# A change to a kernel

A Trainium2 kernel in raw Bass. Each change is traced through the code before it is run; then its result is given, and at the end why.

## The inputs

The reference program's inputs, by name, type and shape:

~~~text
x: float32 [16, 256, 256]
ctx_1024: float32 [16, 256, 256]
mask_BxS2_bf1: bool [16, 256]
mask_BxS2_bk0: bool [16, 256]
L0_xattn_w_q: float32 [256, 256]
L0_xattn_w_k: float32 [256, 64]
L0_xattn_w_v: float32 [256, 64]
L0_xattn_w_out: float32 [256, 256]
L0_ffn_dw_kernel: float32 [256, 1, 3]
L0_ffn_dw_bias: float32 [256]
L0_ffn_pw_w: float32 [256, 256]
L0_ffn_pw_b: float32 [256]
L0_ffn_router_w: float32 [8, 256]
L0_ffn_router_b: float32 [8]
L0_ffn_expert_w: float32 [8, 256, 256]
L0_ffn_expert_b: float32 [8, 256]
L0_ffn_out_w: float32 [256, 256]
L0_ffn_out_b: float32 [256]
L0_ffn_norm_w: float32 [256]
L0_ffn_ff_down_w: float32 [64, 256]
L0_ffn_ff_down_b: float32 [64]
L0_ffn_ff_up_w: float32 [256, 64]
L0_ffn_ff_up_b: float32 [256]
~~~

## The kernel

This version passes the check below. Parts that the changes do not touch are left out, as marked.

~~~python
import math
import numpy as np
import concourse.bass as bass
from concourse import mybir
from contextlib import ExitStack
F32 = mybir.dt.float32
F32R = mybir.dt.float32r
BF16 = mybir.dt.bfloat16
U32 = mybir.dt.uint32
U8 = mybir.dt.uint8
ALU = mybir.AluOpType
ACT = mybir.ActivationFunctionType
AX = mybir.AxisListType
B, T, D = 16, 256, 256
NH, NG, DH = 16, 4, 16
R = NH // NG
P = 128
NT, NK = T // P, D // P
NE, TOPK = 8, 2
HID = D // 4
HALF = DH // 2
LN_EPS, RMS_EPS = 1e-5, 1e-6
Q_TERMS = (0, 0, 1, 1, 0, 2)
K_TERMS = (0, 1, 0, 1, 2, 0)
MASK_ROW = len(Q_TERMS) * DH
MAX_ROW = MASK_ROW + 1
S_ROWS = MASK_ROW + 1
MAX_TERMS = 2
ST_ROWS = MAX_ROW + MAX_TERMS
MASKED = -float(2.0 ** 100)
W_SIZES = (("q", NK * D), ("out", NK * D), ("pw", NK * D), ("router", NK * NE), ("moe_out", NK * D),
# ... lines 32 to 36 left out
W_COLS = _at
EARLY = W_AT["q"][1]
MIDDLE = W_AT["experts"][0]
B_EXPERTS, B_MOE_OUT, B_UP, B_ROUTER = 0, NE * D, NE * D + D, NE * D + 2 * D
B_COLS = B_ROUTER + NE
BC_EXPERTS, BC_MOE_OUT, BC_UP, BC_ROUTER = 0, NE * D // P, NE * D // P + D // P, NE * D // P + 2 * D // P
BC_COLS = BC_ROUTER + 1
POOL_CONSTS = 11
WORK_COLS = 2 * NG * 2 * T + 2 * 2 * T + 9 * NT * D + 8 * D + T
CHUNKS = 8
Q_DMAS, K_DMAS = 2 * len(Q_TERMS) + 1, len(K_TERMS) + 1
def rope_tables():
    theta = np.float32(10000.0) ** (-np.arange(0, DH, 2, dtype=np.float32) / np.float32(DH))
    angle = (np.arange(T, dtype=np.float32)[:, None] * theta[None, :].astype(np.float32)).astype(np.float32)
    cos, sin = np.cos(angle).astype(np.float32).T, np.sin(angle).astype(np.float32).T
    scale = np.float32(1.0 / math.sqrt(DH))
    cq, sq = np.repeat(cos, NH, axis=0) * scale, np.repeat(sin, NH, axis=0) * scale
    ck, sk = np.repeat(cos, NG, axis=0), np.repeat(sin, NG, axis=0)
    q = np.stack([cq, cq, sq, -sq], axis=1)
    k = np.stack([np.concatenate([ck, ck]), np.concatenate([sk, -sk])], axis=1)
    return np.ascontiguousarray(q.astype(np.float32)), np.ascontiguousarray(k.astype(np.float32))
def build(nc, a, out):
    ctx = ExitStack()
    def sb(name, shape, dt=F32):
        return ctx.enter_context(nc.sbuf_tensor(name, shape, dt))[:]
    def ps(name, shape, dt=F32):
        return ctx.enter_context(nc.psum_tensor(name, shape, dt))[:]
    def sem(name):
        return ctx.enter_context(nc.semaphore(name))
    with ctx:
        work = sb("work", [P, WORK_COLS])
        carved = [0]
        def carve(*dims):
            n = math.prod(dims)
            view = work[:, carved[0]:carved[0] + n]
            carved[0] += n
            if len(dims) == 1:
                return view
            names = "a b c".split()[:len(dims)]
            return view.rearrange(f"p ({' '.join(names)}) -> p {' '.join(names)}",
                                  **dict(zip(names[1:], dims[1:])))
# ... lines 78 to 95 left out
        pw_b = sb("pw_b", [P, NK])
# ... lines 97 to 111 left out
        key_dram = nc.dram_tensor("key_rows", (B, T), BF16).ap()
        alive_dram = nc.dram_tensor("alive_rows", (B, T), BF16).ap()
# ... lines 114 to 155 left out
        cv_lo = sb("cv_lo", [P, NK, T], F32R)
        sp_ = carve(NK, T)
        u = carve(NK, T)
        u_hi = sb("u_hi", [P, 2, NK, T], F32R)
# ... lines 160 to 165 left out
        top_w = sb("top_w", [P, TOPK, NT])
        hot = sb("hot", [P, NT, 2, NE])
        rw = sb("rw", [P, 2, NT, NE])
        ys = carve(4, 2, D)
        acc = carve(NT, D)
        sq = carve(NT, D)
        ssum = sb("ssum", [P, NT])
        ms3 = sb("ms3", [P, NT])
        rstd3 = sb("rstd3", [P, NT])
        h = carve(NT, D)
        hx = carve(NT, D)
        hT_hi = sb("hT_hi", [P, NK, T], F32R)
        hT_lo = sb("hT_lo", [P, NK, T], F32R)
        cT_hi, cT_lo = hT_hi, hT_lo
        gl = carve(T)
        gl_hi = sb("gl_hi", [P, T], F32R)
        gl_lo = sb("gl_lo", [P, T], F32R)
        y = carve(NT, D)
        sc = [ps(f"sc{n}", [P, 1024]) for n in range(2)]
        e_bank = [ps(f"e{n}", [P, 512]) for n in range(2)]
        g_bank = [ps(f"g{n}", [P, 512]) for n in range(2)]
        names = """w_in wx_in wq_in wk_in small_in mask_in bias_in rope_in pool_const id_ready w_hi_ready w_lo_ready wx_hi_ready wx_lo_ready early_hi early_lo
            const_ready ident_cast bias_zero bias_step bias_rows_in mask_step mask_ready any_mm alive_ready mask_rows_out
            x_in0 x_in1 ctx_in0 ctx_in1 ln1_stats ln1_mv ln1_ve ln1_pow ln1_rstd xn_ready xT_mm xT_hi_ready xT_lo_ready kv_mm q_mm
            rope_q_step rope_k_step q_ready k_ready v_ready t0_ready r1_ready t1_ready t2_ready q_stack_in k_stack_in
            s_mm max_ready m_step m_ready mT_mm mT_ready m_rows_in st_mm exp_ready pv_mm o0_ready o1_ready oT_mm rec_ready on_ready
            onT_mm onT_hi_ready onT_lo_ready att_mm xres_in x1_ready
            ln2_stats ln2_mv ln2_ve ln2_rstd ln2_neg ln2_shift xn2_ready x2T_mm z_ready tap_ready conv_step cv_hi_ready cv_lo_ready pw_mm sp_ready
            u_ready u_hi_ready u_lo_ready rt_mm topv_ready topi_ready topd_ready th_ready rw_step rw_ready
            ex_mm ys_ready comb_step cT_mm cT_hi_ready cT_lo_ready ow_mm sq_ready ms_ready rstd3_ready h_ready hx_ready
            hT_mm hT_hi_ready hT_lo_ready dn_mm gl_ready gl_hi_ready gl_lo_ready up_mm y_ready out_done dve_settled pool_settled""".split()
        S = {n: sem(n) for n in names}
        def wait(eng, name, value):
            if isinstance(value, int) and value <= 0:
                return
            eng.wait_ge(S[name], value)
        def settled(eng, name):
            eng.sem_inc(S[name], 1)
        def live(b):
            return not isinstance(b, int) or 0 <= b < B
        def pipeline(eng, body):
            for b in (-1, 0, 1, 2, 3):
                body(b, b % 2)
            with eng.Fori(4, B - 3, 2) as b:
                body(b, 0)
                body(b + 1, 1)
            for b in (B - 2, B - 1, B, B + 1, B + 2):
                body(b, b % 2)
        def w(part, which):
            lo, hi = W_AT[which]
            return part[:, lo:hi]
        def w_late_k(which):
            lo, hi = W_AT[which]
            return w_late[:, lo - EARLY:hi - EARLY].rearrange("p (k n) -> p k n", k=NK)
        def w_k(part, which):
            return w(part, which).rearrange("p (k n) -> p k n", k=NK)
# ... lines 222 to 224 left out
        def _(sp):
            def load(b, p):
                wait(sp, "xn_ready", 2 * (b - 1))
                sp.dma_start(xin[:, p], a["x_tok"][b]).then_inc(S[f"x_in{p}"], 16)
                wait(sp, "kv_mm", b - 1)
                sp.dma_start(ctxin[:, p], a["ctx_T"][b]).then_inc(S[f"ctx_in{p}"], 16)
# ... lines 231 to 248 left out
            sp.dma_start(bias_c[0:NE, BC_ROUTER:BC_COLS], a["b_router"].rearrange("(p c) -> p c", p=NE)).then_inc(S["bias_in"], 16)
            sp.dma_start(w_late_k("out"), a["w_out"]).then_inc(S["w_in"], 16)
            sp.dma_start(w_late_k("pw"), a["w_pw"]).then_inc(S["w_in"], 16)
            sp.dma_start(w_late_k("router"), a["w_router"]).then_inc(S["w_in"], 16)
            sp.dma_start(w_late_k("moe_out"), a["w_moe_out"]).then_inc(S["w_in"], 16)
            sp.dma_start(w_late_k("down")[:, :, 0:HID], a["w_down"]).then_inc(S["w_in"], 16)
            sp.dma_start(up_late[0:HID], a["w_up"]).then_inc(S["w_in"], 16)
            sp.dma_start(w_late_k("experts"), a["w_experts"]).then_inc(S["wx_in"], 16)
            sp.dma_start(conv_w, a["conv_w"]).then_inc(S["small_in"], 16)
            sp.dma_start(conv_b, a["conv_b"]).then_inc(S["small_in"], 16)
            sp.dma_start(pw_b, a["b_pw"]).then_inc(S["small_in"], 16)
            sp.dma_start(down_b[0:HID], a["b_down"]).then_inc(S["small_in"], 16)
            sp.dma_start(norm_w, a["norm_w"].partition_broadcast(P)).then_inc(S["small_in"], 16)
            sp.wait_ge(S["mask_rows_out"], 32)
            sp.wait_ge(S["const_ready"], 4)
            sp.wait_ge(S["pool_const"], POOL_CONSTS)
            def bias_stack():
                sp.wait_ge(S["bias_step"], 4)
                for n in range(3):
                    for row, col, parts, cols in ((B_EXPERTS, BC_EXPERTS, P, NE * D // P), (B_MOE_OUT, BC_MOE_OUT, P, D // P),
                                                  (B_UP, BC_UP, P, D // P), (B_ROUTER, BC_ROUTER, NE, 1)):
                        sp.dma_start(bias_rows[n:n + 1, row:row + parts * cols],
                                     bias_t[n][0:parts, col:col + cols]).then_inc(S["bias_rows_in"], 16)
            def body(b, p):
# ... lines 273 to 299 left out
                if live(b + 1):
# ... lines 301 to 304 left out
                    for at, t in enumerate(Q_TERMS):
                        for half in range(2):
                            if t == 2 and not (isinstance(n, int) and n == 0):
                                row = at * DH + half * HALF
                                sp.dma_start(q_stack[row:row + HALF, o], qk_t[t][:, half]).then_inc(S["q_stack_in"], 16)
                if isinstance(b, int) and b == -1:
                    bias_stack()
            pipeline(sp, body)
            sp.wait_ge(S["out_done"], 16 * B)
        @block.gpsimd
        def _(pool):
# ... lines 316 to 323 left out
            def const(ins, value):
                ins.then_inc(S["pool_const"], 1)
                pool.wait_ge(S["pool_const"], value)
            g.memset(bias_c, 0.0).then_inc(S["bias_zero"], 1)
            pool.wait_ge(S["bias_zero"], 1)
            const(g.memset(down_b[HID:P], 0.0), 2)
            const(g.memset(w_late_k("down")[:, :, HID:P], 0.0), 3)
            const(g.memset(up_late[HID:P], 0.0), 4)
            const(g.memset(v_aug, 0.0), 5)
# ... lines 333 to 336 left out
            def later_consts():
                const(g.memset(k_stack[MASK_ROW:ST_ROWS], 1.0), 9)
                const(g.memset(bias_rows, 0.0), 10)
                const(g.memset(z, 0.0), 11)
            def ln1_scale(n):
                wait(pool, "ln1_mv", 2 * n + 2)
                wait(pool, "xn_ready", 2 * n)
                settled(pool, "pool_settled")
                g.tensor_scalar(ve1, mv1[:, :, 1], LN_EPS, 1.0, ALU.add, ALU.mult).then_inc(S["ln1_ve"], 1)
                wait(pool, "ln1_ve", n + 1)
                g.tensor_tensor(pw1, ve1, minus_half, ALU.pow).then_inc(S["ln1_pow"], 1)
                if isinstance(n, int) and n == 0:
                    pool.wait_ge(S["alive_ready"], 1)
                wait(pool, "ln1_pow", n + 1)
                g.tensor_tensor(rstd1, pw1, alive_tok[:, bass.ds(n, 1)].rearrange("p o q -> p (o q)"),
                                ALU.mult).then_inc(S["ln1_rstd"], 1)
            def body(b, p):
                o = 1 - p
                Fr, M1, M2 = live(b + 1), live(b - 1), live(b - 2)
                m1, m2, n = b - 1, b - 2, b + 1
                if isinstance(b, int) and b == -1:
                    ln1_scale(0)
                    pool.wait_ge(S["ln1_rstd"], 1)
                    later_consts()
                if Fr:
                    wait(pool, "rope_k_step", 3 * n + 3)
                    wait(pool, "t0_ready", n)
                    wait(pool, "r1_ready", n)
                    if isinstance(b, int) and b == -1:
                        pool.wait_ge(S["const_ready"], 4)
                    g.tensor_tensor(qk[0:64, 2], rk1, rk2, ALU.add).then_inc(S["k_ready"], 1)
                    wait(pool, "rope_q_step", 3 * n + 3)
                    wait(pool, "k_ready", n + 1)
                    g.tensor_tensor(qk[:, 0:2], rq1, rq2, ALU.add).then_inc(S["q_ready"], 1)
                    wait(pool, "t0_ready", n + 1)
                    wait(pool, "t1_ready", n)
                    g.tensor_tensor(qk_r, qk, qk_t[0], ALU.subtract).then_inc(S["r1_ready"], 1)
                if M1:
                    wait(pool, "ln2_ve", m1 + 1)
                    wait(pool, "ln2_mv", 2 * m1 + 2)
                    wait(pool, "xn2_ready", 2 * m1)
                    settled(pool, "pool_settled")
                    g.tensor_scalar(neg2, mv2[:, :, 0], -1.0, None, ALU.mult).then_inc(S["ln2_neg"], 1)
                    g.tensor_tensor(rstd2, ve2, minus_half, ALU.pow).then_inc(S["ln2_rstd"], 1)
                    wait(pool, "ln2_neg", m1 + 1)
                    wait(pool, "ln2_rstd", m1 + 1)
                    g.tensor_tensor(shift2, neg2, rstd2, ALU.mult).then_inc(S["ln2_shift"], 1)
                if M1:
                    wait(pool, "cv_hi_ready", m1 + 1)
                    wait(pool, "pw_mm", m1)
                    g.tensor_tensor(cv_lo, cv, cv_hi.bitcast(F32), ALU.subtract).then_inc(S["cv_lo_ready"], 1)
                if M1:
                    wait(pool, "sp_ready", 2 * m1 + 2)
                    wait(pool, "u_hi_ready", m1)
                    wait(pool, "u_lo_ready", m1)
                    g.tensor_tensor(u, z[:, :, 2:T + 2], sp_, ALU.add).then_inc(S["u_ready"], 1)
                if Fr:
                    wait(pool, "t1_ready", n + 1)
                    wait(pool, "q_stack_in", 16 * Q_DMAS * n)
                    wait(pool, "k_stack_in", 16 * K_DMAS * n)
                    g.tensor_tensor(qk_t[2], qk_r, qk_t[1], ALU.subtract).then_inc(S["t2_ready"], 1)
                if M2:
                    wait(pool, "sq_ready", 2 * m2 + 2)
                    settled(pool, "pool_settled")
                    g.tensor_scalar(ms3, ssum, 1.0 / D, RMS_EPS, ALU.mult, ALU.add).then_inc(S["ms_ready"], 1)
                    wait(pool, "ms_ready", m2 + 1)
                    wait(pool, "h_ready", 2 * m2)
                    g.tensor_tensor(rstd3, ms3, minus_half, ALU.pow).then_inc(S["rstd3_ready"], 1)
                if live(b + 2):
                    ln1_scale(b + 2)
                if M1:
                    wait(pool, "topv_ready", 2 * m1 + 2)
                    g.tensor_tensor(top_d, top_v[:, :, 1], top_v[:, :, 0], ALU.subtract).then_inc(S["topd_ready"], 1)
                    wait(pool, "topi_ready", 2 * m1 + 2)
                    wait(pool, "rw_step", 7 * m1)
                    settled(pool, "pool_settled")
                    g.tensor_copy(top_f, top_i[:, :, 0:TOPK]).then_inc(S["rw_step"], 1)
                if M1:
                    wait(pool, "th_ready", m1 + 1)
                    settled(pool, "pool_settled")
                    g.tensor_scalar(top_w[:, 0], top_th, -0.5, 0.5, ALU.mult, ALU.add).then_inc(S["rw_step"], 1)
                    g.tensor_scalar(top_w[:, 1], top_th, 0.5, 0.5, ALU.mult, ALU.add).then_inc(S["rw_step"], 1)
                    wait(pool, "rw_step", 7 * m1 + 3)
                    wait(pool, "rw_ready", 2 * m1)
                    settled(pool, "pool_settled")
                    for q in range(NT):
                        for k in range(TOPK):
                            g.tensor_scalar(hot[:, q, k], iota8, top_f[:, q, k:k + 1], top_w[:, k, q:q + 1],
                                            ALU.is_equal, ALU.mult).then_inc(S["rw_step"], 1)
                    wait(pool, "rw_step", 7 * m1 + 7)
                    wait(pool, "comb_step", 16 * (m1 - 1))
                    for q in range(NT):
                        g.tensor_tensor(rw[:, o, q], hot[:, q, 0], hot[:, q, 1], ALU.add).then_inc(S["rw_ready"], 1)
                if M2:
                    wait(pool, "h_ready", 2 * m2 + 2)
                    wait(pool, "y_ready", m2)
                    g.tensor_tensor(hx, h, x1[:, p], ALU.add).then_inc(S["hx_ready"], 1)
                    wait(pool, "gl_hi_ready", m2 + 1)
                    wait(pool, "up_mm", m2)
# ... lines 436 to 438 left out
        def _(act):
# ... lines 440 to 445 left out
            def ys_chunk(b, e):
                m = b - 2
                wait(act, "ex_mm", CHUNKS * m + e + 1)
                wait(act, "comb_step", 16 * m + max(0, 4 * ((e - 4) // 2) + 4))
                s.activation(ys[:, e % 4].rearrange("p a d -> p (a d)"), e_bank[e % 2],
                             ACT.Silu).then_inc(S["ys_ready"], 1)
            def exp_chunk(b, c):
                r = c // 2
                wait(act, "st_mm", CHUNKS * b + c + 1)
                wait(act, "pv_mm", 4 * b + r - 1)
                s.activation(probs[:, r % 2, 2 * (c % 2):2 * (c % 2) + 2].rearrange("p g n -> p (g n)"), sc[c % 2],
                             ACT.Exp).then_inc(S["exp_ready"], 1)
            def copy(dst, src, done):
                s.activation(dst, src, ACT.Copy).then_inc(S[done], 1)
            def flat(x):
                return x.rearrange("p k n -> p (k n)")
            def first_hi(n):
                wait(act, "xT_mm", n + 1)
                wait(act, "q_mm", n)
                wait(act, "xT_lo_ready", n)
                copy(flat(xT_hi), g_bank[0], "xT_hi_ready")
            def body(b, p):
                o = 1 - p
                A, Fr, M1, M2 = live(b), live(b + 1), live(b - 1), live(b - 2)
                m1, m2, n = b - 1, b - 2, b + 1
                if isinstance(b, int) and b == -1:
                    first_hi(0)
                if M2:
                    act.preload_act_table(ACT.Silu)
                if M1:
                    wait(act, "onT_mm", m1 + 1)
                    wait(act, "att_mm", m1)
                    wait(act, "onT_lo_ready", m1)
                    copy(flat(onT_hi), g_bank[0], "onT_hi_ready")
                if Fr:
                    wait(act, "q_ready", n + 1)
# ... lines 482 to 495 left out
                if Fr:
                    wait(act, "r1_ready", n + 1)
                    wait(act, "t2_ready", n)
                    copy(flat(qk_t[1]), flat(qk_r), "t1_ready")
                    if isinstance(n, int) and n == 0:
                        for term, ready in ((1, "t1_ready"), (2, "t2_ready")):
                            wait(act, ready, 1)
# ... lines 503 to 508 left out
                if M2:
                    ys_chunk(b, 2)
                if M1:
                    wait(act, "ln2_shift", m1 + 1)
                    wait(act, "x1_ready", m1 + 1)
                    wait(act, "x2T_mm", m1)
                    for q in range(NT):
                        s.activation(xn2[:, q], x1[:, o, q], ACT.Identity, bias=shift2[:, q:q + 1],
                                     scale=rstd2[:, q:q + 1]).then_inc(S["xn2_ready"], 1)
                if M2:
                    for e in range(3, 5):
                        ys_chunk(b, e)
                if M1:
                    wait(act, "x2T_mm", m1 + 1)
                    wait(act, "u_ready", m1)
                    wait(act, "conv_step", 4 * m1)
                    s.activation(z[:, :, 2:T + 2], g_bank[0].rearrange("p (k n) -> p k n", k=NK),
                                 ACT.Copy).then_inc(S["z_ready"], 1)
                    if isinstance(b, int) and b == 1:
                        act.wait_ge(S["small_in"], 80)
                        act.wait_ge(S["wx_lo_ready"], 1)
                    wait(act, "cv_hi_ready", m1)
                    wait(act, "cv_lo_ready", m1)
                    for k in range(NK):
                        s.activation(cv[:, k], g_bank[0][:, k * T:(k + 1) * T], ACT.Identity, scale=conv_w[:, k, 2:3],
                                     bias=conv_b[:, k:k + 1]).then_inc(S["tap_ready"], 1)
                if M2:
                    ys_chunk(b, 5)
                    ys_chunk(b, 6)
                if M1:
                    wait(act, "conv_step", 4 * m1 + 4)
                    wait(act, "pw_mm", m1)
                    wait(act, "cv_lo_ready", m1)
                    copy(flat(cv_hi), flat(cv), "cv_hi_ready")
                if M2:
                    ys_chunk(b, 7)
                if A:
                    wait(act, "mT_mm", b + 1)
                    wait(act, "m_rows_in", 16 * b)
                    copy(mT, g_bank[1].bitcast(BF16)[0:MAX_TERMS * NH, 0:T], "mT_ready")
                    wait(act, "q_stack_in", 16 * Q_DMAS * (b + 1))
                    wait(act, "mT_ready", b + 1)
                    s.dma_start(q_stack[MAX_ROW:MAX_ROW + MAX_TERMS, p], mT).then_inc(S["m_rows_in"], 16)
                if M1:
                    if isinstance(b, int) and b == 1:
                        act.wait_ge(S["small_in"], 80)
                    wait(act, "pw_mm", m1 + 1)
                    for k in range(NK):
                        s.activation(sp_[:, k], g_bank[0][:, k * T:(k + 1) * T], ACT.Silu,
                                     bias=pw_b[:, k:k + 1]).then_inc(S["sp_ready"], 1)
                if A:
                    act.preload_act_table(ACT.Exp)
                    exp_chunk(b, 0)
                    exp_chunk(b, 1)
                if M2:
                    wait(act, "cT_mm", m2 + 1)
                    wait(act, "dn_mm", m2)
                    wait(act, "hT_lo_ready", m2)
                    copy(flat(cT_hi), e_bank[1], "cT_hi_ready")
                if M1:
                    wait(act, "u_ready", m1 + 1)
                    wait(act, "ow_mm", m1 - 1)
                    copy(flat(u_hi[:, o]), flat(u), "u_hi_ready")
                if A:
                    exp_chunk(b, 2)
                    exp_chunk(b, 3)
                if M2:
                    wait(act, "ow_mm", m2 + 1)
                    wait(act, "ms_ready", m2)
                    wait(act, "sq_ready", 2 * m2)
                    for q in range(NT):
                        s.activation(sq[:, q], e_bank[1][:, q * D:(q + 1) * D], ACT.Square,
                                     accum_out=ssum[:, q:q + 1]).then_inc(S["sq_ready"], 1)
                if A:
                    exp_chunk(b, 4)
                    exp_chunk(b, 5)
                if M1:
                    wait(act, "topd_ready", m1 + 1)
                    wait(act, "rw_step", 7 * m1)
                    s.activation(top_th, top_d, ACT.Tanh, scale=0.5).then_inc(S["th_ready"], 1)
                if A:
                    exp_chunk(b, 6)
                    exp_chunk(b, 7)
                if M2:
                    wait(act, "hT_mm", m2 + 1)
                    copy(flat(hT_hi), e_bank[1], "hT_hi_ready")
                if live(b + 2):
                    first_hi(b + 2)
                if isinstance(b, int) and b == -1:
                    act.wait_ge(S["w_in"], 16 * (len(W_SIZES) - 2))
                    copy(w_hi[:, EARLY:MIDDLE], w_late[:, 0:MIDDLE - EARLY], "w_hi_ready")
                    act.wait_ge(S["wx_in"], 16)
                    copy(w_hi[:, MIDDLE:], w_late[:, MIDDLE - EARLY:], "wx_hi_ready")
                if A:
                    wait(act, "pv_mm", 4 * b + 4)
                    wait(act, "oT_mm", 2 * b)
                    copy(o_sb[:, 1], g_bank[1], "o1_ready")
                if M2:
                    act.preload_act_table(ACT.Gelu)
                    wait(act, "dn_mm", m2 + 1)
                    wait(act, "gl_lo_ready", m2)
                    s.activation(gl, e_bank[1][:, 0:T], ACT.Gelu, bias=down_b[:, 0:1]).then_inc(S["gl_ready"], 1)
                    wait(act, "gl_ready", m2 + 1)
                    wait(act, "up_mm", m2)
                    copy(gl_hi, gl, "gl_hi_ready")
            pipeline(act, body)
        @block.vector
        def _(dve):
            v = nc.vector
            v.memset(wk, 0.0).then_inc(S["const_ready"], 1)
            v.memset(ones_f, 1.0).then_inc(S["const_ready"], 1)
            v.memset(zero_c, 0.0).then_inc(S["const_ready"], 1)
            v.memset(qk, 0.0).then_inc(S["const_ready"], 1)
            def link(ins, name, value):
                ins.then_inc(S[name], 1)
                dve.wait_ge(S[name], value)
            def alive():
                dve.wait_ge(S["any_mm"], 1)
                v.tensor_tensor(alive_tok, tok_m, e_bank[0][:, 0:B].unsqueeze(2).to_broadcast([P, B, NT]),
                                ALU.mult).then_inc(S["alive_ready"], 1)
                dve.wait_ge(S["early_hi"], 1)
                v.tensor_tensor(w(w_lo, "q"), w_q, w(w_hi, "q").bitcast(F32), ALU.subtract).then_inc(S["early_lo"], 1)
            def late_biases():
                dve.wait_ge(S["bias_in"], 64)
                link(v.tensor_copy(bias_t[0], bias_c), "bias_step", 1)
                link(v.tensor_tensor(bias_r, bias_c, bias_t[0], ALU.subtract), "bias_step", 2)
                link(v.tensor_copy(bias_t[1], bias_r), "bias_step", 3)
                link(v.tensor_tensor(bias_t[2], bias_r, bias_t[1], ALU.subtract), "bias_step", 4)
            def flat(x):
                return x.rearrange("p k n -> p (k n)")
            def lo_part(dst, src, hi, hi_ready, n, done):
                dve.wait_ge(S[hi_ready], n + 1)
                v.tensor_tensor(flat(dst), src, flat(hi).bitcast(F32), ALU.subtract).then_inc(S[done], 1)
            def maxima(b, c):
                q, g = c // NG, c % NG
                wait(dve, "s_mm", CHUNKS * b + c + 1)
                if c == 0:
                    wait(dve, "m_step", b)
                    wait(dve, "m_ready", b)
                v.tensor_reduce(mx[:, q, R * g:R * g + R], sc[(c + 1) % 2].rearrange("p (r n) -> p r n", r=R),
                                axis=AX.X, op=ALU.max).then_inc(S["max_ready"], 1)
            def combine(b, p, pair):
                m = b - 2
                wait(dve, "ys_ready", CHUNKS * m + 2 * pair + 2)
                if pair == 0:
                    wait(dve, "rw_ready", 2 * m + 2)
                for k in range(2):
                    for q in range(NT):
                        done = 16 * m + 4 * pair + 2 * k + q
                        src = ys[:, (2 * pair + q) % 4, k]
                        weight = rw[:, p, q, 2 * pair + k:2 * pair + k + 1]
                        if pair > 0 or k > 0:
                            wait(dve, "comb_step", 16 * m + max(4 * pair + 2 * k + q - 1, 2))
                            v.scalar_tensor_tensor(acc[:, q], src, weight, acc[:, q], ALU.mult,
                                                   ALU.add).then_inc(S["comb_step"], 1)
            def ln1_stats(n, h):
                wait(dve, f"x_in{h}", 8 * (n - h) + 16)
                wait(dve, "ln1_mv", 2 * n)
                for q in range(NT):
                    v.bn_stats(st1[:, q], xin[:, h, q]).then_inc(S["ln1_stats"], 1)
                wait(dve, "ln1_stats", 2 * n + 2)
                wait(dve, "ln1_ve", n)
                wait(dve, "xn_ready", 2 * n)
                settled(dve, "dve_settled")
                for q in range(NT):
                    v.bn_aggr(mv1[:, q], st1[:, q]).then_inc(S["ln1_mv"], 1)
            def ln1_apply(n, h):
                wait(dve, "ln1_mv", 2 * n + 2)
                wait(dve, "ln1_rstd", n + 1)
                wait(dve, "xT_mm", n)
                for q in range(NT):
                    v.tensor_scalar(xn[:, q], xin[:, h, q], mv1[:, q, 0:1], rstd1[:, q:q + 1], ALU.subtract,
                                    ALU.mult).then_inc(S["xn_ready"], 1)
            ln1_stats(0, 0)
            dve.wait_ge(S["mask_in"], 48)
# ... lines 684 to 688 left out
            def mask_rows():
                v.tensor_copy(qry_m, qry_m8).then_inc(S["mask_step"], 1)
                link(v.tensor_scalar(key_pen, key_m, -1.0, -MASKED, ALU.add, ALU.mult), "mask_step", 6)
                v.tensor_scalar(key_row, key_pen, any_key, None, ALU.mult).then_inc(S["mask_ready"], 1)
                v.tensor_scalar(alive_row, qry_m, any_key, None, ALU.mult).then_inc(S["mask_ready"], 1)
            def rope_k_part(n, o):
                if isinstance(n, int) and n == 0:
# ... lines 696 to 699 left out
                ks = e_bank[0]
                v.tensor_tensor(rk1, ks[0:64, 0:T], rope_k[:, 0], ALU.mult).then_inc(S["rope_k_step"], 1)
                v.tensor_tensor(rk2[32:64], ks[0:32, 0:T], rope_k[0:32, 1], ALU.mult).then_inc(S["rope_k_step"], 1)
                v.tensor_tensor(rk2[0:32], ks[32:64, 0:T], rope_k[32:64, 1], ALU.mult).then_inc(S["rope_k_step"], 1)
                wait(dve, "pv_mm", 4 * (n - 1))
                v.tensor_copy(v_aug[:, o, :, :, 0:DH],
                              ks[:, T:T + NT * NG * DH].rearrange("p (t g d) -> p t g d", t=NT, g=NG)).then_inc(S["v_ready"], 1)
            def rope_q_part(n):
                wait(dve, "q_mm", n + 1)
                wait(dve, "q_ready", n)
                qs = g_bank[1]
                v.tensor_tensor(flat(rq1), qs, flat(rope_q[:, 0:2]), ALU.mult).then_inc(S["rope_q_step"], 1)
                v.tensor_tensor(rq2[:, 1], qs[:, 0:T], rope_q[:, 2], ALU.mult).then_inc(S["rope_q_step"], 1)
                v.tensor_tensor(rq2[:, 0], qs[:, T:2 * T], rope_q[:, 3], ALU.mult).then_inc(S["rope_q_step"], 1)
            def body(b, p):
                o = 1 - p
# ... lines 716 to 718 left out
                if isinstance(b, int) and b == -1:
                    alive()
                    mask_rows()
                    ln1_apply(0, 0)
                    lo_part(xT_lo, g_bank[0], xT_hi, "xT_hi_ready", 0, "xT_lo_ready")
                if Fr:
                    rope_k_part(n, o)
                if M1:
                    wait(dve, "on_ready", 2 * m1)
                    oq = [sc[0][:, q * 512:(q + 1) * 512].rearrange("p (r g d) -> p r g d", r=R, g=NG) for q in range(NT)]
# ... lines 729 to 733 left out
                    for q in range(NT):
                        v.tensor_tensor(on[:, q].rearrange("p (g r d) -> p r g d", g=NG, r=R), oq[q][:, :, :, 0:DH],
                                        rec[:, q].rearrange("p (r g) -> p r g", r=R).unsqueeze(3).to_broadcast([P, R, NG, DH]),
                                        ALU.mult).then_inc(S["on_ready"], 1)
                if Fr:
                    rope_q_part(n)
                if isinstance(b, int) and b == -1:
                    late_biases()
                    dve.wait_ge(S["small_in"], 80)
                if M3:
                    wait(dve, "up_mm", m3 + 1)
                    wait(dve, "hx_ready", m3 + 1)
                    wait(dve, "out_done", 16 * m3)
                    v.tensor_tensor(flat(y), e_bank[1], flat(hx), ALU.add).then_inc(S["y_ready"], 1)
                if A:
                    maxima(b, 0)
                    maxima(b, 1)
                if M1:
                    wait(dve, "att_mm", m1)
                    lo_part(onT_lo, g_bank[0], onT_hi, "onT_hi_ready", m1, "onT_lo_ready")
                if M1:
                    wait(dve, "att_mm", m1 + 1)
                    wait(dve, "xres_in", 16 * (m1 + 1))
                    wait(dve, "hx_ready", m1 - 1)
                    wait(dve, "xn2_ready", 2 * (m1 - 1))
                    v.tensor_tensor(flat(x1[:, o]), g_bank[1], flat(xres), ALU.add).then_inc(S["x1_ready"], 1)
                    wait(dve, "x1_ready", m1 + 1)
                    wait(dve, "ln2_mv", 2 * m1)
                    for q in range(NT):
                        v.bn_stats(st2[:, q], x1[:, o, q]).then_inc(S["ln2_stats"], 1)
                    wait(dve, "ln2_stats", 2 * m1 + 2)
                    wait(dve, "ln2_ve", m1)
                    wait(dve, "ln2_shift", m1)
                    settled(dve, "dve_settled")
                    for q in range(NT):
                        v.bn_aggr(mv2[:, q], st2[:, q]).then_inc(S["ln2_mv"], 1)
                    wait(dve, "ln2_mv", 2 * m1 + 2)
                    wait(dve, "ln2_rstd", m1)
                    v.tensor_scalar(ve2, mv2[:, :, 1], LN_EPS, None, ALU.add).then_inc(S["ln2_ve"], 1)
                if A:
                    maxima(b, 2)
                if M2:
                    combine(b, p, 0)
                if A:
                    maxima(b, 3)
                    maxima(b, 4)
                if M2:
                    combine(b, p, 1)
                if M1:
                    wait(dve, "z_ready", m1 + 1)
                    for tap in (1, 0):
                        for k in range(NK):
                            if tap == 1:
                                wait(dve, "tap_ready", 2 * m1 + k + 1)
                            else:
                                wait(dve, "conv_step", 4 * m1 + k + 1)
                            v.scalar_tensor_tensor(cv[:, k], z[:, k, tap:T + tap], conv_w[:, k, tap:tap + 1], cv[:, k],
                                                   ALU.mult, ALU.add).then_inc(S["conv_step"], 1)
                if A:
                    maxima(b, 5)
                    maxima(b, 6)
                    maxima(b, 7)
                    wait(dve, "max_ready", CHUNKS * (b + 1))
                    wait(dve, "mT_mm", b)
                    link(v.tensor_scalar(mx_t[:, :, 0:NH], mx, -1.0, None, ALU.mult), "m_step", b + 1)
                    v.scalar_tensor_tensor(mx_t[:, :, NH:2 * NH], mx, -1.0, mx_t[:, :, 0:NH], ALU.mult,
                                           ALU.subtract).then_inc(S["m_ready"], 1)
                if M2:
                    combine(b, p, 2)
                    combine(b, p, 3)
                if M2:
                    wait(dve, "dn_mm", m2)
                    lo_part(cT_lo, e_bank[1], cT_hi, "cT_hi_ready", m2, "cT_lo_ready")
                if M1:
                    wait(dve, "u_ready", m1 + 1)
                    lo_part(u_lo[:, o], flat(u), u_hi[:, o], "u_hi_ready", m1, "u_lo_ready")
                if L1:
                    ln1_stats(b + 2, p)
                if isinstance(b, int) and b == 0:
                    dve.wait_ge(S["w_hi_ready"], 1)
                    v.tensor_tensor(w_lo[:, EARLY:MIDDLE], w_late[:, 0:MIDDLE - EARLY],
                                    w_hi[:, EARLY:MIDDLE].bitcast(F32), ALU.subtract).then_inc(S["w_lo_ready"], 1)
                    dve.wait_ge(S["wx_hi_ready"], 1)
                    v.tensor_tensor(w_lo[:, MIDDLE:], w_late[:, MIDDLE - EARLY:],
                                    w_hi[:, MIDDLE:].bitcast(F32), ALU.subtract).then_inc(S["wx_lo_ready"], 1)
                if M2:
                    wait(dve, "rstd3_ready", m2 + 1)
                    wait(dve, "hT_mm", m2)
                    wait(dve, "hx_ready", m2)
                    for q in range(NT):
                        v.scalar_tensor_tensor(h[:, q], e_bank[1][:, q * D:(q + 1) * D], rstd3[:, q:q + 1], norm_w,
                                               ALU.mult, ALU.mult).then_inc(S["h_ready"], 1)
                if M1:
                    wait(dve, "rt_mm", m1 + 1)
                    wait(dve, "topd_ready", m1)
                    settled(dve, "dve_settled")
                    for q in range(NT):
                        v.max(top_v[:, q], g_bank[1][:, q * NE:(q + 1) * NE]).then_inc(S["topv_ready"], 1)
                    wait(dve, "topv_ready", 2 * m1 + 2)
                    wait(dve, "rw_step", 7 * m1)
                    settled(dve, "dve_settled")
                    for q in range(NT):
                        v.max_index(top_i[:, q], top_v[:, q], g_bank[1][:, q * NE:(q + 1) * NE]).then_inc(S["topi_ready"], 1)
                if A:
                    wait(dve, "pv_mm", 4 * b + 2)
                    wait(dve, "oT_mm", 2 * b)
                    v.tensor_copy(o_sb[:, 0], g_bank[0]).then_inc(S["o0_ready"], 1)
                if L1:
                    ln1_apply(b + 2, p)
# ... lines 843 to 845 left out
                if L1:
                    wait(dve, "q_mm", b + 2)
                    lo_part(xT_lo, g_bank[0], xT_hi, "xT_hi_ready", b + 2, "xT_lo_ready")
            pipeline(dve, body)
        @block.tensor
        def _(pe):
# ... lines 852 to 858 left out
            def mm3(dst, l_hi, l_lo, r_hi, r_lo, start, stop):
                t.matmul(dst, l_hi, r_hi, start=start, stop=False)
                t.matmul(dst, l_hi, r_lo, start=False, stop=False)
                return t.matmul(dst, l_lo, r_hi, start=False, stop=stop)
            def bias(dst, at, n, stop=True):
                return t.matmul(dst, ones_b, bias_rows[:, at:at + n], start=False, stop=stop)
            def transposes(dst, src, done):
                for k in range(NK):
                    for q in range(NT):
                        last = t.transpose(dst[:, k * T + q * P:k * T + (q + 1) * P], src[:, q, k * P:(k + 1) * P], ident)
                last.then_inc(S[done], 1)
            def token_major(dst, l_hi, l_lo, which, q):
                for k in range(NK):
                    last = mm3(dst, l_hi[:, k, q * P:(q + 1) * P], l_lo[:, k, q * P:(q + 1) * P],
                               w_k(w_hi, which)[:, k], w_k(w_lo, which)[:, k], k == 0, k == NK - 1)
                return last
            def scores(b, p, c):
                q, g = c // NG, c % NG
                if c == 0:
                    if isinstance(b, int) and b == 0:
                        pe.wait_ge(S["pool_const"], POOL_CONSTS)
                    wait(pe, "exp_ready", CHUNKS * b)
                    wait(pe, "q_stack_in", 16 * Q_DMAS * (b + 1))
                    wait(pe, "k_stack_in", 16 * K_DMAS * (b + 1))
                elif c == 1:
                    wait(pe, "on_ready", 2 * b)
                else:
                    wait(pe, "max_ready", CHUNKS * b + c - 1)
                for r in range(R):
                    last = t.matmul(sc[(c + 1) % 2][:, r * T:(r + 1) * T],
                                    q_stack[0:S_ROWS, p, R * g + r, q * P:(q + 1) * P],
                                    k_stack[0:S_ROWS, p, g], start=True, stop=True)
                last.then_inc(S["s_mm"], 1)
            def scores_T(b, p, r):
                half, kt = r // 2, r % 2
                for j in range(2):
                    c = 2 * r + j
                    if c == 0:
                        wait(pe, "m_rows_in", 16 * (b + 1))
                    elif c >= 2:
                        wait(pe, "exp_ready", CHUNKS * b + c - 1)
                    for i in range(2):
                        g = 2 * j + i
                        last = t.matmul(sc[c % 2][:, i * 512:(i + 1) * 512],
                                        k_stack[0:ST_ROWS, p, g, kt * P:(kt + 1) * P],
                                        q_stack[0:ST_ROWS, p, R * g + 2 * half:R * g + 2 * half + 2],
                                        start=True, stop=True)
                    last.then_inc(S["st_mm"], 1)
            def values(b, p, r):
                half, kt = r // 2, r % 2
                wait(pe, "exp_ready", CHUNKS * b + 2 * r + 2)
                if r == 0:
                    wait(pe, "sp_ready", 2 * b)
                elif r == 2:
                    wait(pe, "topi_ready", 2 * b)
                for g in range(NG):
                    last = t.matmul(g_bank[half][32 * g:32 * g + 32], v_aug[:, p, kt, g], probs[:, r % 2, g],
                                    start=(kt == 0), stop=(kt == NT - 1))
                last.then_inc(S["pv_mm"], 1)
            def experts(b, p, e):
                m = b - 2
                q, ec = e % 2, e // 2
                if e == 0:
                    wait(pe, "ys_ready", CHUNKS * m)
                    if isinstance(b, int) and b == 2:
                        pe.wait_ge(S["wx_lo_ready"], 1)
                    if live(b + 1):
                        wait(pe, "rope_k_step", 3 * b + 6)
                        wait(pe, "v_ready", b + 2)
                elif e == 1:
                    wait(pe, "y_ready", m)
                else:
                    wait(pe, "ys_ready", CHUNKS * m + e - 1)
                for k in range(NK):
                    at = slice(ec * 512, (ec + 1) * 512)
                    mm3(e_bank[e % 2], u_hi[:, p, k, q * P:(q + 1) * P], u_lo[:, p, k, q * P:(q + 1) * P],
                        w_k(w_hi, "experts")[:, k, at], w_k(w_lo, "experts")[:, k, at], k == 0, False)
                bias(e_bank[e % 2], B_EXPERTS + ec * 512, 512).then_inc(S["ex_mm"], 1)
            def keys(n, h):
                wait(pe, f"ctx_in{h}", 8 * (n - h) + 16)
                wait(pe, "v_ready", n)
                wait(pe, "rope_k_step", 3 * n)
                for k in range(NK):
                    t.matmul(e_bank[0][:, 0:T], wk[:, k], ctxin[:, h, k], start=(k == 0), stop=(k == NK - 1))
            def body(b, p):
                o = 1 - p
                A, Fr = live(b), live(b + 1)
                M1, M2, M3 = live(b - 1), live(b - 2), live(b - 3)
                m1, m2, m3, n = b - 1, b - 2, b - 3, b + 1
                if isinstance(b, int) and b == -1:
                    wait(pe, "xn_ready", 2)
                    transposes(g_bank[0], xn, "xT_mm")
                    pe.wait_ge(S["wk_in"], 32)
                    keys(0, 0)
                if Fr:
# ... lines 954 to 958 left out
                    last.then_inc(S["kv_mm"], 1)
                if M1:
                    wait(pe, "o0_ready", m1 + 1)
                    wait(pe, "o1_ready", m1 + 1)
# ... lines 963 to 968 left out
                if Fr:
                    wait(pe, "xT_lo_ready", n + 1)
                    wait(pe, "o1_ready", b)
                    wait(pe, "rope_q_step", 3 * n)
                    if isinstance(n, int) and n == 0:
                        pe.wait_ge(S["early_lo"], 1)
                    for half in range(2):
                        for k in range(NK):
                            at = slice(half * P, (half + 1) * P)
                            last = mm3(g_bank[1][:, half * T:(half + 1) * T], w_k(w_hi, "q")[:, k, at],
                                       w_k(w_lo, "q")[:, k, at], xT_hi[:, k], xT_lo[:, k], k == 0, k == NK - 1)
                    last.then_inc(S["q_mm"], 1)
# ... lines 981 to 1023 left out
                if M1:
                    wait(pe, "xn2_ready", 2 * m1 + 2)
                    transposes(g_bank[0], xn2, "x2T_mm")
                if M2:
# ... lines 1028 to 1045 left out
                if M1:
                    wait(pe, "cv_lo_ready", m1 + 1)
                    wait(pe, "tap_ready", 2 * m1 + 2)
                    for half in range(NK):
                        for k in range(NK):
                            at = slice(half * P, (half + 1) * P)
                            last = mm3(g_bank[0][:, half * T:(half + 1) * T], w_k(w_hi, "pw")[:, k, at],
                                       w_k(w_lo, "pw")[:, k, at], cv_hi[:, k], cv_lo[:, k], k == 0, k == NK - 1)
                    last.then_inc(S["pw_mm"], 1)
                if live(b + 2):
                    if M2:
# ... lines 1057 to 1153 left out
def kernel(**inputs):
    import concourse.bacc as _bacc
    from concourse.bass_utils import run_bass_kernel_spmd as _run
    arrays = layouts(inputs)
    nc = _bacc.Bacc("TRN2", target_bir_lowering=False, num_devices=1)
    args = {k: nc.dram_tensor(f"in_{k}", v.shape, mybir.dt.from_np(v.dtype), kind="ExternalInput").ap()
            for k, v in arrays.items()}
    out = nc.dram_tensor("out_y", (B, P, NT, D), F32, kind="ExternalOutput").ap()
    build(nc, args, out)
    r = _run(nc, [{f"in_{k}": v for k, v in arrays.items()}], core_ids=[0])
    y = r.results[0]["out_y"]
    return np.ascontiguousarray(y.transpose(0, 2, 1, 3).reshape(B, T, D))
~~~

## The check

Each version is built for the chip and then run in the instruction-level simulator with its race detector on. The run must end, and the outputs must be finite and agree with the reference within bounds. A version can fail by a data race, a semaphore race, a deadlock, NaN or inf, wrong values, a read of memory that it has not written, or a refusal by the build. The simulator fills memory that was never written with NaN and refuses most reads of bytes that still belong to an earlier tile. The race detector takes semaphore waits and drains, with what follows from them, as order. Queue order serves between TensorE's matmuls and transposes, except in the row-tile case below; on another engine it does not order a compute instruction's write after an earlier compute instruction's read, whatever the distance. It also counts as data races, when nothing orders them, two engines on one PSUM bank and 32-partition quadrant, reads included; two matmuls from different row tiles of one tiling mode into one bank and quadrant; and two Pool instructions in which different Q7 cores both read or both write the same 16 partitions, the cores being counted from each operand's start partition. A wait on an engine's compute instruction covers its earlier compute instructions. Most reads of SBUF or PSUM bytes last written under another tensor's name are refused, padding included.

## Change 1, to the kernel above

~~~diff
--- before.py
+++ after.py
@@ -190,7 +190,7 @@
             rope_q_step rope_k_step q_ready k_ready v_ready t0_ready r1_ready t1_ready t2_ready q_stack_in k_stack_in
             s_mm max_ready m_step m_ready mT_mm mT_ready m_rows_in st_mm exp_ready pv_mm o0_ready o1_ready oT_mm rec_ready on_ready
             onT_mm onT_hi_ready onT_lo_ready att_mm xres_in x1_ready
-            ln2_stats ln2_mv ln2_ve ln2_rstd ln2_neg ln2_shift xn2_ready x2T_mm z_ready tap_ready conv_step cv_hi_ready cv_lo_ready pw_mm sp_ready
+            ln2_stats ln2_mv ln2_ve ln2_rstd ln2_neg ln2_shift xn2_ready x2T_mm z_ready tap_ready conv_step cv_hi_ready cv_lo_ready pw_mm sp_ready silu_step pw_half
             u_ready u_hi_ready u_lo_ready rt_mm topv_ready topi_ready topd_ready th_ready rw_step rw_ready
             ex_mm ys_ready comb_step cT_mm cT_hi_ready cT_lo_ready ow_mm sq_ready ms_ready rstd3_ready h_ready hx_ready
             hT_mm hT_hi_ready hT_lo_ready dn_mm gl_ready gl_hi_ready gl_lo_ready up_mm y_ready out_done dve_settled pool_settled""".split()
@@ -385,8 +385,13 @@
                     wait(pool, "cv_hi_ready", m1 + 1)
                     wait(pool, "pw_mm", m1)
                     g.tensor_tensor(cv_lo, cv, cv_hi.bitcast(F32), ALU.subtract).then_inc(S["cv_lo_ready"], 1)
-                if M1:
-                    wait(pool, "sp_ready", 2 * m1 + 2)
+                if isinstance(b, int) and b == -1:
+                    pool.wait_ge(S["w_in"], 16 * (len(W_SIZES) - 2))
+                    g.tensor_scalar(w_late_k("pw"), w_late_k("pw"), 0.5, None, ALU.mult).then_inc(S["pw_half"], 1)
+                    pool.wait_ge(S["small_in"], 80)
+                    g.tensor_scalar(pw_b, pw_b, 0.5, None, ALU.mult).then_inc(S["pw_half"], 1)
+                if M1:
+                    wait(pool, "silu_step", 4 * m1 + 4)
                     wait(pool, "u_hi_ready", m1)
                     wait(pool, "u_lo_ready", m1)
                     g.tensor_tensor(u, z[:, :, 2:T + 2], sp_, ALU.add).then_inc(S["u_ready"], 1)
@@ -549,15 +554,15 @@
                     wait(act, "q_stack_in", 16 * Q_DMAS * (b + 1))
                     wait(act, "mT_ready", b + 1)
                     s.dma_start(q_stack[MAX_ROW:MAX_ROW + MAX_TERMS, p], mT).then_inc(S["m_rows_in"], 16)
-                if M1:
-                    if isinstance(b, int) and b == 1:
-                        act.wait_ge(S["small_in"], 80)
+                if A:
+                    act.preload_act_table(ACT.Exp)
+                if M1:
                     wait(act, "pw_mm", m1 + 1)
+                    wait(act, "u_ready", m1)
                     for k in range(NK):
-                        s.activation(sp_[:, k], g_bank[0][:, k * T:(k + 1) * T], ACT.Silu,
+                        s.activation(sp_[:, k], g_bank[0][:, k * T:(k + 1) * T], ACT.Tanh,
                                      bias=pw_b[:, k:k + 1]).then_inc(S["sp_ready"], 1)
                 if A:
-                    act.preload_act_table(ACT.Exp)
                     exp_chunk(b, 0)
                     exp_chunk(b, 1)
                 if M2:
@@ -596,6 +601,7 @@
                     first_hi(b + 2)
                 if isinstance(b, int) and b == -1:
                     act.wait_ge(S["w_in"], 16 * (len(W_SIZES) - 2))
+                    act.wait_ge(S["pw_half"], 2)
                     copy(w_hi[:, EARLY:MIDDLE], w_late[:, 0:MIDDLE - EARLY], "w_hi_ready")
                     act.wait_ge(S["wx_in"], 16)
                     copy(w_hi[:, MIDDLE:], w_late[:, MIDDLE - EARLY:], "wx_hi_ready")
@@ -801,6 +807,17 @@
                 if M2:
                     combine(b, p, 2)
                     combine(b, p, 3)
+                if M1:
+                    if isinstance(b, int) and b == 1:
+                        dve.wait_ge(S["pw_half"], 2)
+                    for op in (ALU.mult, ALU.add):
+                        for k in range(NK):
+                            if op == ALU.mult:
+                                wait(dve, "sp_ready", 2 * m1 + k + 1)
+                            else:
+                                wait(dve, "silu_step", 4 * m1 + k + 1)
+                            v.scalar_tensor_tensor(sp_[:, k], g_bank[0][:, k * T:(k + 1) * T], pw_b[:, k:k + 1], sp_[:, k],
+                                                   ALU.add, op).then_inc(S["silu_step"], 1)
                 if M2:
                     wait(dve, "dn_mm", m2)
                     lo_part(cT_lo, e_bank[1], cT_hi, "cT_hi_ready", m2, "cT_lo_ready")
@@ -908,7 +925,7 @@
                 half, kt = r // 2, r % 2
                 wait(pe, "exp_ready", CHUNKS * b + 2 * r + 2)
                 if r == 0:
-                    wait(pe, "sp_ready", 2 * b)
+                    wait(pe, "silu_step", 4 * b)
                 elif r == 2:
                     wait(pe, "topi_ready", 2 * b)
                 for g in range(NG):
~~~

### Trace

1. The diff, hunk by hunk.
   - Names: two new semaphores, `silu_step` and `pw_half`.
   - Pool: at b == -1, two in-place `tensor_scalar` halvings, of `w_late_k("pw")` and `pw_b`, each raising `pw_half`. The wait before `u` moves from `sp_ready` to `silu_step` at 4*m1 + 4.
   - ACT, first hunk: the Exp table preload moves ahead of the pw activation. `Silu` becomes `Tanh`. The `small_in` wait goes and a `u_ready` wait comes. It touches `sp_` and `g_bank[0]`.
   - ACT, second hunk: `pw_half` >= 2 before the `w_hi` copy.
   - DVE: four `scalar_tensor_tensor` per batch, reading `g_bank[0]`, `pw_b` and `sp_`, writing `sp_`, raising `silu_step`.
   - PE: `values` with r == 0 waits `silu_step` 4*b in place of `sp_ready` 2*b.

2. Arithmetic. Let x be the pw product plus its bias and h = x/2. Then silu(x) = x * sigmoid(x) = h * (1 + tanh(h)) = h*tanh(h) + h. With weights and bias halved, `g_bank[0]` + `pw_b` is h, and Tanh gives tanh(h). The first DVE pass computes (g + pw_b) * sp_ = h*tanh(h). The second computes (g + pw_b) + sp_ = h + h*tanh(h). The values are right, and scaling by 0.5 is exact for ordinary floats.

3. Do both halves of the split weight see the halving? ACT waits `pw_half` >= 2 before `copy(w_hi[:, EARLY:MIDDLE], w_late[:, 0:MIDDLE - EARLY], "w_hi_ready")`. DVE forms `w_lo` at b == 0 from `w_late` after `dve.wait_ge(S["w_hi_ready"], 1)`, so it follows the halving as well. Both parts come from the halved tensor.

4. Does Pool scale data that has landed? `w_in` is raised by the loads of out, pw, router, moe_out, down and up: six loads, 96 in total. `16 * (len(W_SIZES) - 2)` is the bound that ACT already uses for the same columns. `small_in` counts five loads, conv_w, conv_b, pw_b, down_b and norm_w, so 80 is the full total. Both waits are on full totals, which is what the Trainium skill's DMA page requires before data counts as landed.

5. Can the new waits at b == -1 close a cycle? Pool reaches them after `r1_ready` and before `t2_ready`. The printed `w_in` and `small_in` loads are issued in SP's preamble, ahead of `sp.wait_ge(S["mask_rows_out"], 32)`, so they need nothing from this part of Pool. ACT waits `t2_ready` 1 in the first trip, which Pool gives after the halvings, and only later waits `pw_half`. Pool's halvings do not wait for that ACT copy. No cycle shows in the printed lines; lines 231 to 248 are left out.

6. Who orders `pw_b` for its readers? ACT passed `pw_half` >= 2 at b == -1, before its first Tanh at b == 1. DVE has its own `dve.wait_ge(S["pw_half"], 2)` at b == 1. The removed `small_in` wait is also repeated earlier in ACT at the z block, and `pw_half` 2 follows `small_in` 80 in any case.

7. Operand legality of the DVE op. `in0` is PSUM, `in1` is SBUF, the scalar is a [P, 1] SBUF operand, and the output is fp32 SBUF. There is one PSUM tensor input, within the VectorE limit. `h` is computed with the same form (`e_bank[1]`, `rstd3`, `norm_w`).

8. `silu_step` values. At b = 1, m1 = 0: mult k=0 gives 1, mult k=1 gives 2, then add k=0 waits 1, add k=1 waits 2, and the total is 4. At b = 8, m1 = 7: the base is 28, the adds wait 29 and 30, and the end is 32. At b = 16, m1 = 15: 60 to 64. Pool's wait 4*m1 + 4 matches each. PE in trip b waits 4*b, which is the end of batch m1 = b - 1, raised in the same trip. The block needs Tanh, which needs `pw_mm` and not `values` of that trip, so there is no cycle here. Reuse of `sp_` by the next Tanh is held by `wait(act, "u_ready", m1)`.

9. `g_bank[0]` is a [P, 512] fp32 tensor: 2 KiB per partition, one bank, all four quadrants. ACT runs `s.activation(sp_[:, k], g_bank[0][:, k * T:(k + 1) * T], ACT.Tanh` for k = 0 and k = 1, each raising `sp_ready`. DVE's mult for k = 0 waits only `wait(dve, "sp_ready", 2 * m1 + k + 1)`, which is 1 at m1 = 0. That value is reached when Tanh k = 0 completes. Is ACT's Tanh k = 1, columns 256 to 511 of the same bank, ordered against DVE's read of columns 0 to 255?

10. Test of that question. Tanh k = 1 has no wait between it and Tanh k = 0, so nothing makes it follow the DVE read. For the other direction, DVE would have to have waited on Tanh k = 1 or on something ACT does after it. DVE's preceding waits at b = 1 include `s_mm`, `max_ready`, `mT_mm` at b, `m_step` and `pw_half`; from b = 2 there is also `ys_ready` up to 8*m + 8. `ys_chunk(b, 7)` stands before the Tanh block in ACT's queue, so it covers nothing there. In trips with A, ACT's own path to Tanh goes through `wait(act, "mT_mm", b + 1)`. The values that the MT product carries are made by DVE's `m_step` and `m_ready` ops, which stand before the new block. So DVE tends to be waiting at `sp_ready` when Tanh k = 0 finishes, exactly while Tanh k = 1 is starting.

11. Consequence. The Trainium skill's PSUM page says that ScalarE and VectorE on one bank and quadrant at once collide, two reads at disjoint columns included. The check counts such a pair as a data race. A wait on Tanh k = 0 covers ACT's earlier compute instructions, not the later Tanh k = 1. The pair mult k = 0 against Tanh k = 1 is therefore unordered at every m1 from 0 to 15. The `tap_ready` loop has the same shape, but there DVE reads only `z`, `cv` and `conv_w` in SBUF, so it shares no bank with ACT's k = 1.

12. The other three DVE ops. Mult k = 1 waits `sp_ready` 2*m1 + 2, after both Tanh instructions, so both adds stand behind that wait too. The same-engine dependence of add on mult through `sp_` is held by `silu_step` 4*m1 + k + 1. The next PE write into the bank by `values` is held at `silu_step` 4*b. Only mult k = 0 is exposed.

13. The table preload. Tanh shares the exp set by the Trainium skill's ScalarE page, so moving the preload ahead of Tanh changes no value. `u` on Pool reads `sp_` after all four steps of its batch.

14. Weighing. Values, counts and progress come out right in the printed lines. The fault met first is the bank conflict on `g_bank[0]` between DVE's mult k = 0 and ACT's Tanh k = 1, first at b = 1. No printed line orders that pair, and no left-out line stands between the two Tanh instructions or inside the DVE block. The forecast is a failure by data race.

Verdict before the run: it fails with a data race (chance of passing: 5 in 100).

### Result

The version failed with a data race.

~~~text
PsumBankConflict: PSUM bank conflict (core 0): DVE READ(g0) and the earlier Activation READ(g0) both use PSUM bank 6, partitions 0-31, and nothing orders them: the earlier instruction is Activation instruction #42 and engine DVE is only synchronized with Activation instructions through #41.
Prior Instruction I-1179 : ACT Activation out=[dt.float32@work_set+6400:[[12032, 128], [1, 256]]] in=[dt.float32@g0_set+256:[[512, 128], [1, 256]], dt.float32@pw_b_set+1:[[2, 128], [1, 1]], 1, 0] func=ActivationFunctionType.Tanh  update:S[sp_ready]++1
Current Instruction I-2416 : DVE TensorScalarPtr wait:S[sp_ready]>=1 out=[dt.float32@work_set+6144:[[12032, 128], [1, 256]]] in=[dt.float32@g0_set:[[512, 128], [1, 256]], dt.float32@pw_b_set:[[2, 128], [1, 1]], dt.float32@work_set+6144:[[12032, 128], [1, 256]]] op0=AluOpType.add reverse0=False op1=AluOpType.mult reverse1=False apply_transpose=False is_tensor_scalar_addr=False is_scalar_tensor_tensor=True is_tensor_tensor_scan=False negate_second_output=False  update:S[silu_step]++1
~~~

## Trying a fix

Steps 9 to 11 found it: DVE I-2416, mult k = 0, waits `sp_ready` >= 1, covering Activation #41. Tanh k = 1, #42 or I-1179, reads `g0` columns 256 to 511 in bank 6, unordered. The mult must wait for both Tanh instructions.

~~~diff
--- before.py
+++ after.py
@@ -814,5 +814,5 @@
                         for k in range(NK):
                             if op == ALU.mult:
-                                wait(dve, "sp_ready", 2 * m1 + k + 1)
+                                wait(dve, "sp_ready", 2 * m1 + 2)
                             else:
                                 wait(dve, "silu_step", 4 * m1 + k + 1)
~~~

At count 2*m1 + 2 both Tanh reads of the bank are complete before any of the four DVE reads. The next ones stay behind `u_ready`. ACT runs its two Tanh instructions back to back without needing `silu_step`, so the stronger wait adds no cycle. PE still waits for `silu_step` 4*b before `values`. What remains is a second fault that the first one hid, in left-out PE lines or in the halving of the weights; the printed lines show none. Chance of passing: 88 in 100.

The patched version passed the check.

The pass confirms that the bank conflict is gone and that no second fault was hidden behind it in the simulator; the patched version was not run on a chip. The patch cures the fault. It gives up only the forbidden overlap. "The mult must wait for both Tanh instructions" is too strong: Tanh k = 1 could instead wait for `silu_step` 4*m1 + 1, which was not run.

## Why change 1 failed

The check and the Trainium skill's PSUM page give the rule: two engines on one bank and quadrant need an order, for ScalarE and VectorE reads of disjoint columns too. Before the change only ACT read the bank here; Pool took `sp_` from SBUF, and PE waited for both activations.

A chip would likely be harmed: the page measures `PSUM_COLLISION` and mostly wrong data for colliding reads when the two overlap. This kernel on a chip: not run.

The trace in hindsight. The forecast was right. Steps 9 to 11 decided it, and they hold. Step 5 left lines 231 to 248 open; the patched version, which keeps the same Pool and ACT waits, settles that for the simulator, as it does the arithmetic and the `silu_step` counts.

To carry over. When a second engine starts to use a PSUM bank that another engine uses in several instructions, check that each pair of accesses that share a 32-partition quadrant is ordered one way or the other, even where both are reads and the columns are disjoint. Either the second engine's first wait covers the last of the other's instructions, or those not covered wait for the second engine's access.
